# A change to a kernel

A Trainium2 kernel in raw Bass. Each change is traced through the code before it is run; then its result is given, and at the end why.

## The inputs

From the reference program:

~~~python
kernel_name = 'mk_decoder_postln_d1_seqx_r4_6a3bc6'
~~~

The reference program's inputs, by name, type and shape:

~~~text
x: float32 [64, 128, 256]
ctx_1024: float32 [64, 128, 256]
L0_attn_Wq: float32 [256, 256]
L0_attn_Wk: float32 [256, 256]
L0_attn_Wv: float32 [256, 256]
L0_attn_Wf: float32 [256, 256]
L0_attn_bf: float32 [256]
L0_attn_Wg: float32 [256, 256]
L0_attn_Wout: float32 [256, 256]
L0_attn_gamma: float32 [256]
L0_attn_beta: float32 [256]
L0_xattn_Wq: float32 [256, 256]
L0_xattn_bq: float32 [256]
L0_xattn_Wk: float32 [256, 256]
L0_xattn_bk: float32 [256]
L0_xattn_Wv: float32 [256, 256]
L0_xattn_bv: float32 [256]
L0_xattn_Wo: float32 [256, 256]
L0_xattn_bo: float32 [256]
L0_ffn_w_gate: float32 [768, 256]
L0_ffn_w_up: float32 [768, 256]
L0_ffn_w_down: float32 [256, 768]
~~~

## The kernel

This version passes the check below. Parts that the changes do not touch are left out, as marked.

~~~python
from contextlib import ExitStack
import concourse.bass as bass
from concourse import mybir
ALU = mybir.AluOpType
ACT = mybir.ActivationFunctionType
AX = mybir.AxisListType
F32 = mybir.dt.float32
F16 = mybir.dt.float16
BF16 = mybir.dt.bfloat16
I16 = mybir.dt.int16
U16 = mybir.dt.uint16
RMAX = bass.bass_isa.ReduceOp.max
P = 128
B, S, D = 64, 128, 256
H, HD = 16, 16
KC = D // P
HALF = 2
HH = H // HALF
FF = 768
FC = FF // P
# ... lines 21 to 27 left out
class Chain:
    def __init__(self, eng, sem, start=0):
        self.eng, self.sem, self.start, self.n = eng, sem, start, 0
    def did(self, ins):
        ins.then_inc(self.sem, 1)
        self.n += 1
    def wait(self):
        self.eng.wait_ge(self.sem, self.start + self.n)
    def wait_apart(self, seen):
        self.wait()
        self.eng.sem_inc(seen, 1)
def wait_if(eng, sem, value):
    if not (isinstance(value, int) and value <= 0):
        eng.wait_ge(sem, value)
def setup_block(nc, t, w):
    with ExitStack() as ctx:
        def sb(name, shape, dt=F32):
            return ctx.enter_context(nc.sbuf_tensor(name, shape, dt))
        def sem(name):
            return ctx.enter_context(nc.semaphore(name))
# ... lines 48 to 60 left out
        ones = sb("ones_row", [1, P])
        tps = [ctx.enter_context(nc.psum_tensor(f"setup_ps{i}", [P, 512], F32)) for i in range(2)]
        loaded = sem("setup_loaded")
        ident_set = sem("ident_set")
        vec = sem("setup_vec")
        quantised = sem("setup_quantised")
        turned = sem("setup_turned")
        taken = sem("setup_taken")
        row_made = sem("setup_row_made")
        NT = 16 // 4 + 2 * FC * KC // 4 + KC * FC // 4
        with nc.Block() as block:
            @block.sync
            def _(sp):
                for i, name in enumerate(XW):
                    sp.dma_start(raw[:, i], w[name].rearrange("(c p) d -> p c d", p=P)).then_inc(loaded, 16)
                sp.dma_start(rawf[:, 0], w["up"].rearrange("(c p) d -> p c d", p=P)).then_inc(loaded, 16)
                sp.dma_start(rawf[:, 1], w["gate"].rearrange("(c p) d -> p c d", p=P)).then_inc(loaded, 16)
                sp.dma_start(rawd[:], w["down"].rearrange("(c p) d -> p c d", p=P)).then_inc(loaded, 16)
# ... lines 79 to 86 stand in the diff
                for dst, src in (("gamma", "gamma"), ("beta", "beta"), ("bq", "bq"), ("bk", "bk")):
                    sp.dma_start(t[dst][:], w[src].rearrange("(c p) -> p c", p=P), allow_slow_non_contiguous=True).then_inc(loaded, 16)
                for dst in ("bv", "bo"):
                    sp.dma_start(t[dst][:], w[dst].partition_broadcast(P)).then_inc(loaded, 16)
                sp.wait_ge(loaded, 16 * 26)
            @block.gpsimd
            def _(pool):
                nc.gpsimd.memset(t["ident"][:], 0.0).then_inc(ident_set, 1)
                pool.wait_ge(ident_set, 1)
                nc.gpsimd.affine_select(out=t["ident"][:], in_=t["ident"][:], compare_op=ALU.not_equal, fill=1.0,
                                        base=0, pattern=[[-1, P]], channel_multiplier=1).then_inc(ident_set, 1)
            @block.vector
            def _(dve):
                V = nc.vector
                c = Chain(dve, vec)
                dve.wait_ge(ident_set, 2)
                dve.wait_ge(loaded, 16 * 26)
                ident = t["ident"]
# ... lines 105 to 111 stand in the diff
                c.did(V.tensor_reduce(t["pick"][:], ident.rearrange("p (g h) -> p h g", h=H), AX.X, ALU.add))
                c.wait()
                c.did(V.tensor_copy(t["pick_b"][:], t["pick"][:].unsqueeze(2).to_broadcast([P, H, P])))
                c.did(V.tensor_scalar(t["bq"][:], t["bq"][:], 1.0 / HD ** 0.5, None, ALU.mult))
                c.did(V.tensor_scalar(t["gamma"][:], t["gamma"][:], 0.5, None, ALU.mult))
                c.did(V.tensor_scalar(t["beta"][:], t["beta"][:], 0.5, None, ALU.mult))
                for s in range(2):
                    c.did(V.memset(t["v1"][:, s, :, :, HD], 1.0))
                for raw_, s_, r_, ci, nch in ((rawf, su, ru, cu, 2 * FC), (rawd, sd, rd, cd, KC)):
                    flat = raw_.rearrange("p a c d -> p (a c d)") if raw_ is rawf else raw_.rearrange("p c d -> p (c d)")
# ... lines 122 to 124 left out
                    c.wait()
                    c.did(V.tensor_scalar(s_[:], s_[:], 1.0 / 7.0, TINY, ALU.mult, ALU.max))
                    c.wait()
# ... lines 128 to 130 left out
                    c.wait()
                    c.did(V.reciprocal(ci[:], top[:]))
                    c.did(V.tensor_tensor(blocks, blocks, r_[:].unsqueeze(2).to_broadcast([P, nb, QBLOCK]), ALU.mult))
                    c.wait()
# ... lines 135 to 137 left out
                    c.wait()
                    c.did(V.tensor_tensor(blocks, blocks, s_[:].unsqueeze(2).to_broadcast([P, nb, QBLOCK]), ALU.mult))
                    c.wait()
                dve.sem_inc(quantised, 1)
                n = 0
                def bank():
                    nonlocal n
                    n += 1
                    dve.wait_ge(turned, n)
                    return tps[(n - 1) % 2]
                for i in range(4):
                    src = bank()
                    V.tensor_copy(t["w_x"][:, i].rearrange("p k o -> p (k o)"), src[:]).then_inc(taken, 1)
                for hi, lo in ([(t["w_uh"], t["w_ul"])] * (2 * FC * KC // 4) + [(t["w_dh"], t["w_dl"])] * (KC * FC // 4)):
                    src = bank()
# ... lines 153 to 155 left out
                    c.wait()
                    V.tensor_tensor(l_, src[:], h_, ALU.subtract).then_inc(taken, 1)
                dve.wait_ge(row_made, 1)
                c.did(V.tensor_copy(cdt[:], tps[0][0:1, 0:D]))
                c.wait()
                dve.sem_inc(quantised, 1)
# ... lines 162 to 164 left out
            def _(pe):
                T = nc.tensor
                ident = t["ident"]
# ... lines 168 to 179 left out
                up = [rawf[:, a, c_, kc * P:(kc + 1) * P] for kc in range(KC) for a in range(2) for c_ in range(FC)]
                for g in range(len(up) // 4):
                    four(up[4 * g:4 * g + 4])
                dn = [rawd[:, oc, c_ * P:(c_ + 1) * P] for c_ in range(FC) for oc in range(KC)]
                for g in range(len(dn) // 4):
                    four(dn[4 * g:4 * g + 4])
                pe.wait_ge(taken, NT)
                for oc in range(KC):
                    m = T.transpose(tps[0][0:1, oc * P:(oc + 1) * P], cdm[:, oc:oc + 1], ident[:])
                m.then_inc(row_made, 1)
# ... lines 190 to 406 stand in the diff
    NV, NG = 4, 2
    with ExitStack() as ctx:
        def sb(name, shape, dt=F32):
            return ctx.enter_context(nc.sbuf_tensor(name, shape, dt))
        def sem(name):
            return ctx.enter_context(nc.semaphore(name))
        def bank(name):
            return ctx.enter_context(nc.psum_tensor(name, [P, 512], F32))
        xs = sb("att_x", [P, 2, 2, D])
        cs = sb("att_ctx", [P, 2, 2, D])
        os_ = sb("att_o", [P, 2, 2, D])
        xT = sb("att_xT", [P, KC, 2 * P])
# ... lines 419 to 428 left out
        kT = sb("att_kT", [P, 2, KC, 2 * P])
        qT = sb("att_qT", [P, KC, 2 * P])
        qm = sb("att_qm", [P, 2, KC, 2, HH, P])
# ... lines 432 to 452 left out
        a_loaded = [sem(f"a_loaded{i}") for i in range(2)]
# ... lines 454 to 457 left out
        q = {n: sem(n) for n in names}
        def steps(eng, step):
            step(0, 0, 0, True, False)
            with eng.Fori(0, (NP - 2) // 2) as j:
                for u in range(2):
                    step(2 * j + 1 + u, (1 + u) % 2, j + u, True, True)
            step(NP - 1, 1, (NP - 2) // 2, True, True)
            step(NP, 0, NP // 2, False, True)
        def has_next(p, front):
            return front and not (isinstance(p, int) and p == NP - 1)
        with nc.Block() as block:
            @block.sync
            def _(sp):
                def load(pair, slot):
                    rows = bass.ds(2 * pair, 2)
                    for dst, src in ((xs, x_d), (cs, ctx_d), (os_, o_d)):
                        sp.dma_start(dst[:, slot], src[rows].rearrange("b t d -> t b d")).then_inc(a_loaded[slot], 16)
# ... lines 475 to 481 left out
            def _(pe):
                T = nc.tensor
                ident = t["ident"]
# ... lines 485 to 492 left out
                def across(bank_, wt, rhs, done):
                    for oc in range(KC):
                        for kc in range(KC):
                            m = T.matmul(bank_[:, oc * 2 * P:(oc + 1) * 2 * P], wt[:, kc, oc * P:(oc + 1) * P],
                                         rhs[:, kc], start=(kc == 0), stop=(kc == KC - 1))
                    m.then_inc(done, 1)
# ... lines 499 to 504 left out
                def scores(n, s, b):
                    for g in range(4):
                        pe.wait_ge(q["s_taken"], 4 * n + g + 1)
                        for m_ in range(4):
                            h = 4 * g + m_
                            m = T.matmul(SB[g % 2][:, m_ * P:(m_ + 1) * P], qm[:, s, h // HH, b, h % HH],
                                         kT[:, s, h // HH, b * P:(b + 1) * P], start=True, stop=True)
                        m.then_inc(q["s_made"], 1)
# ... lines 513 to 548 left out
                def step(p, s, before, front, attn):
                    n0, so = 2 * p - 2, 1 - s
# ... lines 551 to 604 left out
                act.sem_inc(q["e_ready"], CR)
# ... lines 606 to 794 left out
def feedforward_block(nc, t, g_d, u_d, out_d):
    TOK = 512
# ... lines 797 to 800 left out
    W = HC * TOK
    I_MULT = 65536.0
    with ExitStack() as ctx:
        def sb(name, shape, dt=F32):
            return ctx.enter_context(nc.sbuf_tensor(name, shape, dt))
        def sem(name):
            return ctx.enter_context(nc.semaphore(name))
# ... lines 808 to 819 left out
        banks = [ctx.enter_context(nc.psum_tensor(f"ff_bank{i}", [P, 512], F32)) for i in range(6)]
# ... lines 821 to 842 left out
                    dve.sem_inc(q["part"], 1)
# ... lines 844 to 850 left out
                        V.tensor_scalar(xi[:, s], t["x2"][:, bass.ds(n * BT, BT), :].rearrange("p b d -> p (b d)"),
                                        one(R_X), None, ALU.mult).then_inc(q["whole"], 1)
# ... lines 853 to 881 left out
                    dve.sem_inc(q["part"], 1)
# ... lines 883 to 894 left out
                def _(pool):
                    pool.wait_ge(q["part"], 1)
                    nc.gpsimd.partition_all_reduce(topa[:, 0:1], top1[:, 0:1], P, RMAX).then_inc(q["all"], 1)
                    pool.wait_ge(q["part"], 2)
                    nc.gpsimd.partition_all_reduce(topa[:], top1[:], P, RMAX).then_inc(q["all"], 1)
# ... lines 900 to 934 left out
                    def keep(n):
                        for part in range(2):
                            act.wait_ge(q["turned"], 4 + 2 * n + part + 1)
                            A.activation(xq[:, bass.ds(n, 1), part].rearrange("p a k n -> p (a k n)"),
                                         turnb[part][:], ACT.Copy).then_inc(q["kept"], 1)
# ... lines 940 to 947 left out
        def middle_sweep(name, a, scratch, pre):
            with ExitStack() as c2:
                def sb2(nm, shape, dt=F32):
                    return c2.enter_context(nc.sbuf_tensor(name + nm, shape, dt))
# ... lines 952 to 961 left out
                    def _(pe):
                        with pe.Fori(0, NT) as n:
                            tile = xq[:, bass.ds(n, 1)].rearrange("p a h k n -> p (a h) k n")
                            for c in range(FC):
                                pe.wait_ge(q["rounded"], n * FC + c + 1)
                                chunk_products(nc.tensor, banks[c], a, c, tile, q["made"])
# ... lines 968 to 1000 left out
                                pool.sem_inc(q["seen"], 1)
# ... lines 1002 to 1029 left out
                        dve.sem_inc(q["part"], 1)
# ... lines 1031 to 1059 left out
                        def load(n, s):
                            sp.dma_start(src[:, s], part(scratch[0], n, s)).then_inc(loaded[s], 16)
                        def store(n, s):
                            sp.wait_ge(q["prod"], 2 + 2 * n + s + 1)
                            sp.dma_start(part(scratch[1], n, s), ob[:, s]).then_inc(stored[s], 16)
# ... lines 1065 to 1081 left out
        with ExitStack() as c4:
            def sb4(nm, shape, dt=F32):
                return c4.enter_context(nc.sbuf_tensor("s4_" + nm, shape, dt))
# ... lines 1085 to 1100 left out
            with nc.Block() as block:
# ... lines 1102 to 1105 left out
                    def load(n, s):
                        sp.dma_start(pin[:, s], u_d[bass.ds(n, 1)].rearrange("a p n -> (a p) n")).then_inc(loaded[s], 16)
                    def store(n, s):
                        sp.wait_ge(q["outs"], BT + BT * (n + 1))
                        sp.dma_start(out_d[bass.ds(n * BT, BT)].rearrange("b t d -> t b d"), ob[:, s]).then_inc(stored[s], 16)
# ... lines 1111 to 1125 left out
                def _(act):
                    A = nc.scalar
# ... lines 1128 to 1133 left out
                    def normed(n, s, before):
                        act.wait_ge(stored[s], 16 * (before + 1))
                        act.wait_ge(q["shift"], n + 1)
                        for b in range(BT):
                            A.activation(ob[:, s, b], y[:, s, b * D:(b + 1) * D], ACT.Identity, bias=nb[:, s, b:b + 1],
                                         scale=rs[:, s, b:b + 1]).then_inc(q["outs"], 1)
# ... lines 1140 to 1148 left out
                def _(pe):
                    T = nc.tensor
                    pe.sem_inc(q["made"], 4)
                    with pe.Fori(0, NT // 2) as j:
                        for u in range(2):
                            n = 2 * j + u
                            pe.wait_ge(q["low"], 4 + 2 * n + 2)
                            for b in range(BT):
                                bank_ = banks[2 * u + b // 2][:, b % 2 * D:(b % 2 + 1) * D]
# ... lines 1158 to 1160 left out
                                for c in range(FC):
                                    at = slice(c * TOK + b * S, c * TOK + (b + 1) * S)
# ... lines 1163 to 1169 left out
                def _(pool):
                    G = nc.gpsimd
                    def add(n, s):
                        pool.wait_ge(q["scaled"], 4 + 2 * n + 2)
                        G.tensor_tensor(y[:, s], y[:, s], t["x2"][:, bass.ds(n * BT, BT), :].rearrange("p b d -> p (b d)"),
                                        ALU.add).then_inc(q["added"], 1)
# ... lines 1176 to 1183 left out
                def _(dve):
# ... lines 1185 to 1195 left out
                    def scaled(n, s):
                        wait_if(dve, q["outs"], BT * n)
                        for i in range(2):
                            dve.wait_ge(q["made"], 4 + 2 * n + i + 1)
                            V.tensor_tensor(y[:, s, i * 2 * D:(i + 1) * 2 * D].rearrange("p (b d) -> p b d", b=2),
                                            banks[2 * s + i].rearrange("p (b d) -> p b d", b=2),
                                            t["top_d"][:].unsqueeze(1).to_broadcast([P, 2, D]), ALU.mult).then_inc(q["scaled"], 1)
                    def stats(n, s):
                        c = Chain(dve, q["chain"], n * PER)
                        dve.wait_ge(q["added"], n + 1)
# ... lines 1206 to 1210 left out
                        c.wait()
                        assert c.n == PER
                        V.tensor_scalar(mv[:, s, :, 1], mv[:, s, :, 1], EPS, None, ALU.add).then_inc(q["var"], 1)
                    def shift(n, s):
                        dve.wait_ge(q["rstd"], n + 1)
                        V.scalar_tensor_tensor(nb[:, s], mv[:, s, :, 0], -1.0, rs[:, s], ALU.mult,
                                               ALU.mult).then_inc(q["shift"], 1)
                    def step(n, s, before, first=False, ahead=True):
                        scaled(n, s)
                        if ahead:
                            rounded(n + 2, s, before + 1)
                        stats(n, s)
                        if ahead:
                            low(n + 2, s)
                        shift(n, s)
# ... lines 1226 to 1234 left out
def decoder_layer(nc, x_d, ctx_d, w, out_d):
    with ExitStack() as ctx:
        def sb(name, shape, dt=F32):
            return ctx.enter_context(nc.sbuf_tensor(name, shape, dt))
        NT = B * S // 512
        stats_seen = ctx.enter_context(nc.semaphore("stats_seen"))
        o_d = nc.dram_tensor("rec_scratch", (B, S, D), F32).ap()
        g_d = nc.dram_tensor("gate_scratch", (NT, P, FC * 512), F32).ap()
        u_d = nc.dram_tensor("product_scratch", (NT, P, FC * 512), F32).ap()
        t = {
            "ident": sb("ident", [P, P]), "ident_b": sb("ident_b", [P, P], BF16), "ident_h": sb("ident_h", [P, P], F16),
            "half_pow": sb("half_pow", [P, 4]), "stats_seen": stats_seen,
            "w_uh": sb("w_uh", [P, KC * 2 * FC * P], F16), "w_ul": sb("w_ul", [P, KC * 2 * FC * P], F16),
            "w_dh": sb("w_dh", [P, FC * D], F16), "w_dl": sb("w_dl", [P, FC * D], F16),
            "top_u": sb("top_u", [P, 2 * FC]), "top_d": sb("top_d", [P, D]),
            "x2": sb("x2", [P, B, D]), "x2_top": sb("x2_top", [P, B]),
        }
        with ExitStack() as early:
            def se(name, shape, dt=F32):
# ... lines 1254 to 1261 stand in the diff
                "gamma": se("gamma", [P, KC]), "beta": se("beta", [P, KC]),
                "bq": se("bq", [P, KC]), "bk": se("bk", [P, KC]),
                "bv": se("bv", [P, D]), "bo": se("bo", [P, D]),
                "v1": se("v1", [P, 2, 2, H, HD + 1]),
            })
            setup_block(nc, t, w)
            recurrence_block(nc, t, x_d, o_d)
            attention_block(nc, t, x_d, ctx_d, o_d)
        feedforward_block(nc, t, g_d, u_d, out_d)
# ... lines 1271 to 1291 left out
~~~

## The check

Each version is built for the chip and then run in the instruction-level simulator with its race detector on. The run must end, and the outputs must be finite and agree with the reference within bounds. A version can fail by a data race, a semaphore race, a deadlock, NaN or inf, wrong values, a read of memory that it has not written, or a refusal by the build. The simulator fills memory that was never written with NaN and refuses most reads of bytes that still belong to an earlier tile.

## Change 1, to the kernel above

~~~diff
--- before.py
+++ after.py
@@ -79,8 +79,7 @@
                 for kc in range(KC):
                     rows = slice(kc * P, (kc + 1) * P)
                     for i, name in enumerate(["q", "k", "v", "f"]):
-                        sp.dma_start(t["w_rec"][:, kc, :, i, :],
-                                     w[name][rows].rearrange("p (h c) -> p h c", h=HALF)).then_inc(loaded, 16)
+                        sp.dma_start(t["w_rec"][:, kc, i, :], w[name][rows]).then_inc(loaded, 16)
                     sp.dma_start(t["w_g"][:, kc, :], w["g"][rows]).then_inc(loaded, 16)
                     sp.dma_start(t["w_out"][:, kc, :], w["out"][rows]).then_inc(loaded, 16)
                 sp.dma_start(t["bf_row"][:], w["bf"].rearrange("(a d) -> a d", a=1)).then_inc(loaded, 16)
@@ -105,7 +104,6 @@
                 c.did(V.tensor_copy(t["ident_b"][:], ident[:]))
                 c.did(V.tensor_copy(t["ident_h"][:], ident[:]))
                 c.did(V.memset(ones[:], 1.0))
-                c.did(V.memset(t["ones64"][:], 1.0))
                 c.did(V.memset(t["half_pow"][:], -0.5))
                 c.did(V.tensor_reduce(t["own"][:], ident.rearrange("p (v d) -> p v d", v=HH), AX.X, ALU.add))
                 c.did(V.memset(t["mparts"][:], 0.0))
@@ -190,217 +188,364 @@
                 pe.wait_ge(quantised, 2)
                 T.matmul(tps[1][:, 0:D], ones[:], cdt[:], start=True, stop=True).then_inc(row_made, 1)
 def recurrence_block(nc, t, x_d, o_d):
-    T = 8
-    NB = S // T
-    XS = 4
-    R = 4
-    KV_POOL = (5,)
-    KV_VECTOR = [h for h in range(HH) if h not in KV_POOL]
-    NPJ = 4
-    IJ = HD * HD
-    KEPT = HH - 1
+    NP = B // 2
+    NC = 4
+    CH = P // NC
+    NR = 4
+    SUB = CH // NR
+    FLOOR = -18.0
+    NE = 3 + NR
+    EXPS = NR + NE - 1
+    TAKES = 7
     with ExitStack() as ctx:
         def sb(name, shape, dt=F32):
             return ctx.enter_context(nc.sbuf_tensor(name, shape, dt))
         def sem(name):
             return ctx.enter_context(nc.semaphore(name))
-        xin = sb("rec_x", [P, XS, D])
-        xT = sb("rec_xT", [P, 2, KC, P])
-        qkv = sb("rec_qkv", [P, 2, T, 3, P])
-        gate = sb("rec_gate", [P, 2, T + 1, P])
-        last = sb("rec_last", [P, IJ * (T + 1)])
-        spread = sb("rec_spread", [P, 2, IJ * (T + 1)])
-        outb = sb("rec_out", [P, 2, T, P])
-        tp = [ctx.enter_context(nc.psum_tensor(f"rec_tp{i}", [P, 512], F32)) for i in range(2)]
-        pj = [ctx.enter_context(nc.psum_tensor(f"rec_pj{i}", [P, 512], F32)) for i in range(NPJ)]
-        x_loaded = [sem(f"x_loaded{i}") for i in range(XS)]
-        x_turned = sem("x_turned")
-        xT_ready = sem("xT_ready")
-        projected = sem("projected")
-        qkvg_ready = sem("qkvg_ready")
-        kv_v = sem("kv_v")
-        kv_g = sem("kv_g")
-        scanned = sem("scanned")
-        gates_spread = sem("gates_spread")
-        carried = sem("carried")
-        sq_made = sem("sq_made")
-        summed = sem("summed")
-        stored = [sem(f"stored{i}") for i in range(2)]
-        zeroed = sem("rec_zeroed")
-        CR = 2
-        o_view = o_d.rearrange("b t (h c) -> h b t c", h=HALF)
-        x2_flat = t["x2"].rearrange("p b d -> p (b d)")
-        def states_row(h):
-            return x2_flat[:, h * IJ * (T + 1):(h + 1) * IJ * (T + 1)] if h < KEPT else last[:]
-        def states(h):
-            return states_row(h).rearrange("p (i j t) -> p i j t", i=HD, j=HD)
-        def over(ap, h, axis, n):
-            ap = ap[:, :, h * HD:(h + 1) * HD].rearrange("p t c -> p c t")
-            return ap.unsqueeze(axis).to_broadcast([P, HD, HD, n])
-        def product_kv(eng, engine, i, slot, h, done):
-            eng.wait_ge(summed, HH * i + h + 1)
-            eng.wait_ge(carried, HH * i + h + 1)
-            eng.wait_ge(qkvg_ready, 2 * (NPJ + T * i + T))
-            engine.tensor_tensor(states(h)[:, :, :, 1:], over(qkv[:, slot, :, 2], h, 2, T), over(qkv[:, slot, :, 1], h, 1, T),
-                                 ALU.mult).then_inc(done, 1)
+        def bank(name):
+            return ctx.enter_context(nc.psum_tensor(name, [P, 512], F32))
+        until = sb("rec_until", [P, P])
+        marks = sb("rec_marks", [P, NR + 3, P])
+        sums_of = sb("rec_sums_of", [P, NE, P], F16)
+        parity = sb("rec_parity", [P, 2])
+        eights = sb("rec_eights", [P, P // SUB])
+        sixteens = sb("rec_sixteens", [P, HH])
+        hidden = sb("rec_hidden", [P, NR])
+        ones_row = sb("rec_ones_row", [1, P])
+        ones_col = sb("rec_ones_col", [P, 1])
+        xs = sb("rec_x", [P, 2, 2, D])
+        xT = sb("rec_xT", [P, KC, 2 * P])
+        kT = sb("rec_kT", [P, 2, KC, 2 * P])
+        qm = sb("rec_qm", [P, 2, KC, 2, 2 * P])
+        v = sb("rec_v", [P, 2, 2 * D])
+        zc = sb("rec_z", [P, 2 * D])
+        ez = sb("rec_ez", [P, 2 * D])
+        nl = sb("rec_nl", [P, 2 * D])
+        nh = sb("rec_nh", [P, 2 * D], F16)
+        nlo = sb("rec_nlo", [P, 2 * D], F16)
+        spare = t["x2"].rearrange("p b d -> p (b d)")
+        cut = [0, 2 * (EXPS - NR) * 2 * D, 2 * EXPS * 2 * D, 2 * EXPS * 2 * D + 2 * H * P]
+        e = spare[:, cut[0]:cut[1]].rearrange("p (s k n) -> p s k n", s=2, k=EXPS - NR)
+        um = spare[:, cut[1]:cut[2]].rearrange("p (s r n) -> p s r n", s=2, r=NR)
+        mt = spare[:, cut[2]:cut[3]].rearrange("p (b h n) -> p b h n", b=2, h=H)
+        wa = sb("rec_wa", [P, 2, 2 * D])
+        tmp = sb("rec_tmp", [P, 2 * H, NR + 2, HD])
+        o = sb("rec_o", [P, 2, 2 * D])
+        F = [bank("rec_f0"), bank("rec_f1")]
+        E = [bank("rec_e0"), bank("rec_e1")]
+        M = [bank("rec_m0"), bank("rec_m1")]
+        O = [bank("rec_o0"), bank("rec_o1")]
+        loaded = [sem(f"rec_loaded{i}") for i in range(2)]
+        stored = [sem(f"rec_stored{i}") for i in range(2)]
+        names = """marked consts consts_ready x_made xT_ready vf_made v_ready z_ready ez_ready lg_ready n_ready q_made q_ready
+            k_made k_ready e_made e_ready w_ready mt_made mt_ready o_made o_taken added out_ready seen""".split()
+        q = {n: sem("rec_" + n) for n in names}
+        def steps(eng, step):
+            step(0, 0, 0, True, False)
+            with eng.Fori(0, (NP - 2) // 2) as j:
+                for u in range(2):
+                    step(2 * j + 1 + u, (1 + u) % 2, j + u, True, True)
+            step(NP - 1, 1, (NP - 2) // 2, True, True)
+            step(NP, 0, NP // 2, False, True)
+        def rows(j):
+            return slice(CH * j, CH * (j + 1))
+        def taken_after(k):
+            return TAKES + min(k, 5) + (2 if k > 5 else 0)
         with nc.Block() as block:
             @block.sync
             def _(sp):
-                for u in range(2):
-                    sp.sem_inc(stored[u], 32)
                 def load(pair, slot):
-                    for k in range(2):
-                        sp.dma_start(xin[k * B:(k + 1) * B, slot, :], x_d[:, bass.ds(pair * 2 + k, 1), :]
-                                     .rearrange("b a d -> b (a d)")).then_inc(x_loaded[slot], 16)
-                def store(i, slot):
-                    sp.wait_ge(summed, HH + HH * (i + 1))
-                    for h in range(HALF):
-                        sp.dma_start(o_view[h][:, bass.ds(i * T, T), :],
-                                     outb[h * B:(h + 1) * B, slot]).then_inc(stored[slot], 16)
-                def load_block(i):
-                    for p in range(XS):
-                        sp.wait_ge(x_turned, CR + XS * (i - 1) + p + 1)
-                        load(XS * i + p, p)
-                for pair in range(XS):
-                    load(pair, pair)
-                load_block(1)
-                with sp.Fori(0, NB // 2 - 1) as j:
+                    sp.dma_start(xs[:, slot], x_d[bass.ds(2 * pair, 2)].rearrange("b t d -> t b d")).then_inc(loaded[slot], 16)
+                def store(pair, slot):
+                    sp.wait_ge(q["out_ready"], pair + 1)
+                    sp.dma_start(o_d[bass.ds(2 * pair, 2)].rearrange("b t d -> t b d"),
+                                 o[:, slot].rearrange("p (b d) -> p b d", b=2)).then_inc(stored[slot], 16)
+                for s in range(2):
+                    sp.sem_inc(stored[s], 16)
+                load(0, 0)
+                load(1, 1)
+                with sp.Fori(0, NP // 2 - 1) as j:
                     for u in range(2):
-                        load_block(2 * j + u + 2)
+                        sp.wait_ge(q["x_made"], 2 * j + u + 1)
+                        load(2 * j + 2 + u, u)
                         store(2 * j + u, u)
-                store(NB - 2, 0)
-                store(NB - 1, 1)
-                for u in range(2):
-                    sp.wait_ge(stored[u], 32 + 16 * NB)
+                store(NP - 2, 0)
+                store(NP - 1, 1)
+                for s in range(2):
+                    sp.wait_ge(stored[s], 16 + 8 * NP)
+            @block.gpsimd
+            def _(pool):
+                G = nc.gpsimd
+                G.memset(until[:], 1.0).then_inc(q["marked"], 1)
+                G.memset(marks[:], 1.0).then_inc(q["marked"], 1)
+                pool.wait_ge(q["marked"], 2)
+                def keep(out, pattern, base):
+                    G.affine_select(out=out, in_=out, compare_op=ALU.is_ge, fill=0.0, base=base, pattern=pattern,
+                                    channel_multiplier=-1).then_inc(q["marked"], 1)
+                keep(until[:], [[1, P]], 0)
+                for r in range(NR):
+                    keep(marks[:, r].rearrange("p (c w) -> p c w", c=NC), [[CH, NC], [0, CH]], SUB * r + SUB // 2 - 1)
+                keep(marks[:, NR].rearrange("p (c w) -> p c w", w=SUB), [[SUB, P // SUB], [0, SUB]], SUB // 2 - 1)
+                keep(marks[:, NR + 1].rearrange("p (c w) -> p c w", c=2), [[2 * CH, 2], [0, 2 * CH]], CH - 1)
+                keep(marks[:, NR + 2], [[0, P]], 2 * CH - 1)
             @block.tensor
             def _(pe):
-                E = nc.tensor
-                pe.sem_inc(x_turned, CR)
-                pe.sem_inc(projected, 3)
-                with pe.Fori(0, NB) as i:
-                    for p in range(T // 2):
-                        pair = i * (T // 2) + p
-                        pe.wait_ge(x_loaded[p % XS], 32 * (i + 1))
-                        pe.wait_ge(xT_ready, pair + 1)
+                T = nc.tensor
+                ident = t["ident"]
+                wr = t["w_rec"]
+                def turn(p, s, before):
+                    pe.wait_ge(loaded[s], 16 * (before + 1))
+                    wait_if(pe, q["k_ready"], p)
+                    for kc in range(KC):
+                        for b in range(2):
+                            m = T.transpose(F[0][:, (2 * kc + b) * P:(2 * kc + b + 1) * P],
+                                            xs[:, s, b, kc * P:(kc + 1) * P], ident[:])
+                    m.then_inc(q["x_made"], 1)
+                def value_gate(p, b):
+                    if b == 0:
+                        wait_if(pe, q["q_ready"], 2 * p)
+                    pe.wait_ge(q["xT_ready"], p + 1)
+                    bank_ = F[1 - b]
+                    for kc in range(KC):
+                        T.matmul(bank_[:], xT[:, kc, b * P:(b + 1) * P], wr[:, kc, 2:4].rearrange("p a d -> p (a d)"),
+                                 start=(kc == 0), stop=False)
+                    T.matmul(bank_[:, D:], ones_row[:], t["bf_row"][:], start=False, stop=True).then_inc(q["vf_made"], 1)
+                def across(p, i, bank_, b, done):
+                    pe.wait_ge(q["v_ready"], 2 * p + b + 1)
+                    for oc in range(KC):
                         for kc in range(KC):
-                            m = E.transpose(tp[p % 2][:, kc * P:(kc + 1) * P], xin[:, p % XS, kc * P:(kc + 1) * P],
-                                            t["ident"][:])
-                        m.then_inc(x_turned, 1)
-                        pe.wait_ge(xT_ready, CR + pair + 1)
-                        for k in range(2):
-                            step = i * T + 2 * p + k
-                            pe.wait_ge(qkvg_ready, 2 * step + 2)
-                            for h in range(HALF):
-                                o = pj[(2 * p + k) % NPJ][h * B:(h + 1) * B, :]
-                                for kc in range(KC):
-                                    E.matmul(o, xT[:, p % 2, kc, k * B:(k + 1) * B],
-                                             t["w_rec"][:, kc, h].rearrange("p a c -> p (a c)"),
-                                             start=(kc == 0), stop=False)
-                                m = E.matmul(o[:, 3 * P:], t["ones64"][:], t["bf_row"][:, h * P:(h + 1) * P],
-                                             start=False, stop=True)
-                            m.then_inc(projected, 1)
+                            m = T.matmul(bank_[:, oc * 2 * P:(oc + 1) * 2 * P], wr[:, kc, i, oc * P:(oc + 1) * P],
+                                         xT[:, kc], start=(kc == 0), stop=(kc == KC - 1))
+                    m.then_inc(done, 1)
+                def scores(n, s, b, d):
+                    if b == 0 and d == 0:
+                        pe.wait_ge(q["q_ready"], 2 * n + 2)
+                        pe.wait_ge(q["k_ready"], n + 1)
+                    wait_if(pe, q["mt_ready"], 8 * n + 4 * b + 2 * d)
+                    toks = slice(b * P, (b + 1) * P)
+                    for oc in range(KC):
+                        for u in range(2):
+                            r = rows(2 * d + u)
+                            m = T.matmul(M[u][:, oc * 2 * P:(oc + 1) * 2 * P].rearrange("p (m n) -> p m n", m=2),
+                                         kT[r, s, oc, toks], qm[r, s, oc, :, toks], start=True, stop=True)
+                            if oc == KC - 1:
+                                m.then_inc(q["mt_made"], 1)
+                def exponents(p, s, k):
+                    if k == 0:
+                        pe.wait_ge(q["consts_ready"], 1)
+                        pe.wait_ge(q["n_ready"], 2 * p + 2)
+                        wait_if(pe, q["e_ready"], EXPS * p - 1)
+                    else:
+                        wait_if(pe, q["e_ready"], EXPS * p + (0 if k == 1 else NR + k - 2))
+                    bank_ = E[(s + k) % 2]
+                    for half_ in (nh, nlo):
+                        m = T.matmul(bank_[:], sums_of[:, k], half_[:], start=(half_ is nh), stop=(half_ is nlo))
+                    m.then_inc(q["e_made"], 1)
+                def inside(n, s, b, g):
+                    k = 2 * b + g
+                    if k == 0:
+                        pe.wait_ge(q["w_ready"], 2 + 2 * n + 2)
+                    if g == 0:
+                        pe.wait_ge(q["mt_ready"], 8 * n + 4 * b + 4)
+                    pe.wait_ge(q["o_taken"], TAKES * n + taken_after(k - 2 + 1) if k >= 2 else TAKES * n + 5 + k * 2)
+                    pe.sem_inc(q["seen"], 1)
+                    for h in range(HH):
+                        for c in range(NC):
+                            hd = HH * g + h
+                            m = T.matmul(O[k % 2][rows(c), h * NR * HD:(h + 1) * NR * HD].rearrange("p (r i) -> p r i", r=NR),
+                                         mt[rows(c), b, hd, rows(c)],
+                                         e[rows(c), s, 0:NR, b * D + hd * HD:b * D + (hd + 1) * HD], start=True, stop=True)
+                    m.then_inc(q["o_made"], 1)
+                def before_half(n):
+                    pe.wait_ge(q["o_taken"], TAKES * n + taken_after(3))
+                    pe.sem_inc(q["seen"], 1)
+                    for b in range(2):
+                        for hd in range(H):
+                            at = slice(b * D + hd * HD, b * D + (hd + 1) * HD)
+                            m = T.matmul(O[0][2 * CH:, at], mt[0:2 * CH, b, hd, 2 * CH:], wa[0:2 * CH, 1, at], start=True, stop=True)
+                    m.then_inc(q["o_made"], 1)
+                def before_quarter(n):
+                    pe.wait_ge(q["o_taken"], TAKES * n + taken_after(4))
+                    pe.sem_inc(q["seen"], 1)
+                    for b in range(2):
+                        for hd in range(H):
+                            at = slice(b * D + hd * HD, b * D + (hd + 1) * HD)
+                            for c in (0, 2):
+                                m = T.matmul(O[1][rows(c + 1), at], mt[rows(c), b, hd, rows(c + 1)], wa[rows(c), 0, at],
+                                             start=True, stop=True)
+                    m.then_inc(q["o_made"], 1)
+                def step(p, s, before, front, back):
+                    n, so = p - 1, 1 - s
+                    if front:
+                        turn(p, s, before)
+                    if back:
+                        scores(n, so, 0, 0)
+                    if front:
+                        value_gate(p, 0)
+                    if back:
+                        scores(n, so, 0, 1)
+                    if front:
+                        value_gate(p, 1)
+                    if back:
+                        scores(n, so, 1, 0)
+                    if front:
+                        across(p, 0, F[1], 0, q["q_made"])
+                    if back:
+                        scores(n, so, 1, 1)
+                    if front:
+                        across(p, 1, F[0], 1, q["k_made"])
+                    for k in range(6):
+                        if back:
+                            if k < 4:
+                                inside(n, so, k // 2, k % 2)
+                            elif k == 4:
+                                before_half(n)
+                            else:
+                                before_quarter(n)
+                        if front:
+                            exponents(p, s, k)
+                    if front:
+                        exponents(p, s, 6)
+                steps(pe, step)
             @block.scalar
             def _(act):
                 A = nc.scalar
-                act.sem_inc(xT_ready, CR)
-                act.sem_inc(qkvg_ready, 2 * NPJ)
-                def turn_out(i, p):
-                    pair = i * (T // 2) + p
-                    act.wait_ge(x_turned, CR + pair + 1)
-                    act.wait_ge(projected, 2 * pair + 1)
-                    A.activation(xT[:, p % 2].rearrange("p k n -> p (k n)"), tp[p % 2][:, 0:KC * P],
-                                 ACT.Copy).then_inc(xT_ready, 1)
-                def project_out(i, slot, p):
-                    for s in (2 * p, 2 * p + 1):
-                        act.wait_ge(projected, 3 + T * i + s + 1)
-                        A.activation(qkv[:, slot, s].rearrange("p a c -> p (a c)"), pj[s % NPJ][:, 0:3 * P],
-                                     ACT.Copy).then_inc(qkvg_ready, 1)
-                        A.activation(gate[:, slot, 1 + s], pj[s % NPJ][:, 3 * P:], ACT.Sigmoid).then_inc(qkvg_ready, 1)
-                def carry(i, h):
-                    act.wait_ge(scanned, HH + HH * i + h + 1)
-                    A.activation(states(h)[:, :, :, 0], states(h)[:, :, :, T], ACT.Copy).then_inc(carried, 1)
-                def spread_gates(i, slot, h):
-                    act.wait_ge(qkvg_ready, 2 * (NPJ + T * i + T))
-                    act.wait_ge(scanned, HH * i + HH + h - 1)
-                    A.activation(spread[:, h % 2].rearrange("p (i j t) -> p i j t", i=HD, j=HD),
-                                 over(gate[:, slot], h, 2, T + 1), ACT.Copy).then_inc(gates_spread, 1)
-                def ahead(i, slot):
-                    for h in range(HH):
-                        if h < 2:
-                            turn_out(i + 1, h)
-                        if h == 3:
-                            act.wait_ge(summed, HH * i + HH)
-                        if 3 <= h < 3 + T // 2:
-                            project_out(i + 1, 1 - slot, h - 3)
-                        if h in (3, 4):
-                            turn_out(i + 1, h - 1)
-                        if h < HH - 1:
-                            spread_gates(i, slot, h + 1)
-                        else:
-                            spread_gates(i + 1, 1 - slot, 0)
-                        carry(i, h)
-                act.wait_ge(zeroed, 3)
-                act.sem_inc(carried, HH)
-                turn_out(0, 0)
-                turn_out(0, 1)
-                for p in range(T // 2):
-                    project_out(0, 0, p)
-                    if p + 2 < T // 2:
-                        turn_out(0, p + 2)
-                spread_gates(0, 0, 0)
-                with act.Fori(0, NB // 2 - 1) as j:
-                    for u in range(2):
-                        ahead(2 * j + u, u)
-                ahead(NB - 2, 0)
-                for h in range(HH):
-                    if h < HH - 1:
-                        spread_gates(NB - 1, 1, h + 1)
-                    carry(NB - 1, h)
+                A.preload_act_table_set("natural_log_exp_and_others")
+                def step(p, s, before, front, back):
+                    if not front:
+                        return
+                    act.wait_ge(q["x_made"], p + 1)
+                    A.activation(xT.rearrange("p k n -> p (k n)"), F[0][:], ACT.Copy).then_inc(q["xT_ready"], 1)
+                    act.wait_ge(q["w_ready"], 2 * p) if not isinstance(p, int) or p else None
+                    for b in range(2):
+                        act.wait_ge(q["z_ready"], 2 * p + b + 1)
+                        A.activation(v[:, s, b * D:(b + 1) * D], F[1 - b][:, 0:D], ACT.Copy).then_inc(q["v_ready"], 1)
+                    A.activation(ez[:], zc[:], ACT.Exp, scale=-1.0).then_inc(q["ez_ready"], 1)
+                    act.wait_ge(q["ez_ready"], p + 1)
+                    wait_if(act, q["n_ready"], 2 * p)
+                    A.activation(nl[:], ez[:], ACT.Ln, bias=ones_col[:]).then_inc(q["lg_ready"], 1)
+                    act.wait_ge(q["q_made"], p + 1)
+                    for m in range(2):
+                        A.activation(qm[:, s, :, m], F[1].rearrange("p (k n) -> p k n", k=KC), ACT.Copy,
+                                     scale=parity[:, m:m + 1]).then_inc(q["q_ready"], 1)
+                    act.wait_ge(q["k_made"], p + 1)
+                    A.activation(kT[:, s].rearrange("p k n -> p (k n)"), F[0][:], ACT.Copy).then_inc(q["k_ready"], 1)
+                    act.wait_ge(q["o_taken"], TAKES * p if not isinstance(p, int) or p else TAKES)
+                    act.wait_ge(q["e_made"], NE * p + 1)
+                    for r in range(NR):
+                        A.activation(um[:, s, r], E[s][:], ACT.Exp, bias=hidden[:, r:r + 1]).then_inc(q["e_ready"], 1)
+                    for k in range(1, NE):
+                        act.wait_ge(q["e_made"], NE * p + k + 1)
+                        A.activation(e[:, s, k - 1], E[(s + k) % 2][:], ACT.Exp).then_inc(q["e_ready"], 1)
+                act.wait_ge(q["consts_ready"], 1)
+                steps(act, step)
             @block.vector
             def _(dve):
                 V = nc.vector
-                dve.sem_inc(summed, HH)
-                dve.sem_inc(scanned, HH)
-                def kv(j, r, h):
-                    if h in KV_VECTOR:
-                        product_kv(dve, V, R * j + r, r % 2, h, kv_v)
-                def scan(j, r, h):
-                    i = R * j + r
-                    if h in KV_VECTOR:
-                        dve.wait_ge(kv_v, len(KV_VECTOR) * i + KV_VECTOR.index(h) + 1)
-                    else:
-                        dve.wait_ge(kv_g, len(KV_POOL) * i + KV_POOL.index(h) + 1)
-                    dve.wait_ge(carried, HH * i + h + 1)
-                    dve.wait_ge(gates_spread, HH * i + h + 1)
-                    V.tensor_tensor_scan(states_row(h), spread[:, h % 2], states_row(h), 0.0,
-                                         ALU.mult, ALU.add).then_inc(scanned, 1)
-                def total(j, r, h):
-                    dve.wait_ge(sq_made, HH * (R * j + r) + h + 1)
-                    if h == 0:
-                        dve.wait_ge(stored[r % 2], 32 * (R // 2 * j + r // 2 + 1))
-                    V.tensor_reduce(outb[:, r % 2, :, h * HD:(h + 1) * HD].rearrange("p t c -> p c t"),
-                                    states(h)[:, :, :, 1:].rearrange("p i j t -> p i t j"),
-                                    AX.X, ALU.add).then_inc(summed, 1)
-                with dve.Fori(0, NB // R) as j:
-                    for n in range(R * HH + 4):
-                        for stage, late in ((scan, 1), (kv, 0), (total, 4)):
-                            if 0 <= n - late < R * HH:
-                                stage(j, (n - late) // HH, (n - late) % HH)
-            @block.gpsimd
-            def _(pool):
-                G = nc.gpsimd
-                G.memset(gate[:, :, 0], 0.0).then_inc(zeroed, 1)
-                G.memset(x2_flat[:, 0:KEPT * IJ * (T + 1)].rearrange("p (n t) -> p n t", t=T + 1)[:, :, 0], 0.0).then_inc(zeroed, 1)
-                G.memset(last.rearrange("p (n t) -> p n t", t=T + 1)[:, :, 0], 0.0).then_inc(zeroed, 1)
-                with pool.Fori(0, NB // R) as j:
-                    for r in range(R):
-                        i = R * j + r
-                        for h in range(HH):
-                            if h + 2 in KV_POOL:
-                                product_kv(pool, G, i, r % 2, h + 2, kv_g)
-                            pool.wait_ge(carried, HH + HH * i + h + 1)
-                            G.tensor_tensor(states(h)[:, :, :, 1:], states(h)[:, :, :, 1:], over(qkv[:, r % 2, :, 0], h, 1, T),
-                                            ALU.mult).then_inc(sq_made, 1)
+                c = Chain(dve, q["consts"])
+                ident = t["ident"]
+                dve.sem_inc(q["w_ready"], 2)
+                dve.sem_inc(q["o_taken"], TAKES)
+                c.did(V.memset(ones_row[:], 1.0))
+                c.did(V.memset(ones_col[:], 1.0))
+                c.did(V.memset(tmp[:, :, NR:], 0.0))
+                c.did(V.memset(sums_of[:], 0.0))
+                c.did(V.tensor_reduce(sixteens[:], ident.rearrange("p (n w) -> p n w", w=HD), AX.X, ALU.add))
+                c.did(V.tensor_reduce(eights[:], ident.rearrange("p (n w) -> p n w", w=SUB), AX.X, ALU.add))
+                c.wait()
+                c.did(V.tensor_reduce(parity[:], sixteens.rearrange("p (n m) -> p m n", m=2), AX.X, ALU.add))
+                c.did(V.tensor_reduce(hidden[:], eights.rearrange("p (n r) -> p r n", r=NR), AX.X, ALU.add))
+                c.wait()
+                c.did(V.tensor_scalar(hidden[:], hidden[:], -1.0, 300.0, ALU.add, ALU.mult))
+                dve.wait_ge(q["marked"], 2 + 1 + NR + 3)
+                c.did(V.tensor_tensor(sums_of[:, 0], marks[:, NR], until[:], ALU.subtract))
+                for r in range(NR):
+                    upto = slice(0, SUB * (r + 1))
+                    c.did(V.tensor_tensor(sums_of[:, 1 + r].rearrange("p (c w) -> p c w", c=NC)[:, :, upto],
+                                          until.rearrange("p (c w) -> p c w", c=NC)[:, :, upto],
+                                          marks[:, r].rearrange("p (c w) -> p c w", c=NC)[:, :, upto], ALU.subtract))
+                for k, w in ((NR + 1, CH), (NR + 2, 2 * CH)):
+                    parts = [x_.rearrange("p (c m w) -> p c m w", m=2, w=w)
+                             for x_ in (sums_of[:, k], until[:], marks[:, k])]
+                    c.did(V.tensor_tensor(parts[0][:, :, 0], parts[1][:, :, 0], parts[2][:, :, 0], ALU.subtract))
+                    c.did(V.tensor_tensor(parts[0][:, :, 1], parts[2][:, :, 1], parts[1][:, :, 1], ALU.subtract))
+                c.wait()
+                dve.sem_inc(q["consts_ready"], 1)
+                def scores_out(n, b, d):
+                    for u in range(2):
+                        j = 2 * d + u
+                        dve.wait_ge(q["mt_made"], 8 * n + 4 * b + 2 * d + u + 1)
+                        V.tensor_tensor(mt[:, b].rearrange("p (a j m) n -> p j a m n", a=KC, m=2)[:, j],
+                                        M[u].rearrange("p (a m n) -> p a m n", a=KC, m=2),
+                                        until[:].unsqueeze(1).unsqueeze(1).to_broadcast([P, KC, 2, P]),
+                                        ALU.mult).then_inc(q["mt_ready"], 1)
+                def floor(p, b):
+                    if b == 0:
+                        wait_if(dve, q["ez_ready"], p)
+                    dve.wait_ge(q["vf_made"], 2 * p + b + 1)
+                    V.tensor_scalar(zc[:, b * D:(b + 1) * D], F[1 - b][:, D:], FLOOR, None, ALU.max).then_inc(q["z_ready"], 1)
+                def split(p):
+                    dve.wait_ge(q["lg_ready"], p + 1)
+                    wait_if(dve, q["e_made"], NE * p)
+                    V.tensor_copy(nh[:], nl[:]).then_inc(q["n_ready"], 1)
+                    dve.wait_ge(q["n_ready"], 2 * p + 1)
+                    V.tensor_tensor(nlo[:], nl[:], nh[:], ALU.subtract).then_inc(q["n_ready"], 1)
+                def weighted(n, s, part):
+                    if part == 0:
+                        dve.wait_ge(q["e_ready"], EXPS * (n + 1))
+                    out = e[:, s, 0:NR] if part == 0 else wa[:]
+                    src = e[:, s, 0:NR] if part == 0 else e[:, s, NR:]
+                    V.tensor_tensor(out, src, v[:, s].unsqueeze(1).to_broadcast([P, out.shape[1], 2 * D]),
+                                    ALU.mult).then_inc(q["w_ready"], 1)
+                def inside_out(n, s, k):
+                    dve.wait_ge(q["o_made"], 6 * n + k + 1)
+                    if k == 0:
+                        wait_if(dve, q["added"], 2 * n)
+                    V.tensor_tensor(tmp[:, k * HH:(k + 1) * HH, 0:NR], O[k % 2].rearrange("p (h r i) -> p h r i", r=NR, i=HD),
+                                    um[:, s, :, k * HH * HD:(k + 1) * HH * HD].rearrange("p r (h i) -> p h r i", i=HD),
+                                    ALU.mult).then_inc(q["o_taken"], 1)
+                def half_out(n, s):
+                    dve.wait_ge(q["o_made"], 6 * n + 5)
+                    V.tensor_tensor(tmp[2 * CH:, :, NR], O[0][2 * CH:].rearrange("p (h i) -> p h i", i=HD),
+                                    e[2 * CH:, s, NR + 1].rearrange("p (h i) -> p h i", i=HD), ALU.mult).then_inc(q["o_taken"], 1)
+                def quarter_out(n, s):
+                    dve.wait_ge(q["o_made"], 6 * n + 6)
+                    for j in (1, 3):
+                        V.tensor_tensor(tmp[rows(j), :, NR + 1], O[1][rows(j)].rearrange("p (h i) -> p h i", i=HD),
+                                        e[rows(j), s, NR].rearrange("p (h i) -> p h i", i=HD), ALU.mult).then_inc(q["o_taken"], 1)
+                def total(n, s, before):
+                    dve.wait_ge(q["o_taken"], TAKES + TAKES * (n + 1))
+                    V.tensor_tensor(tmp[:, :, 0:3], tmp[:, :, 0:3], tmp[:, :, 3:6], ALU.add).then_inc(q["added"], 1)
+                    out = o[:, s].rearrange("p (h i) -> p h i", i=HD)
+                    dve.wait_ge(stored[s], 16 * (before + 1))
+                    dve.wait_ge(q["added"], 2 * n + 1)
+                    V.tensor_tensor(out, tmp[:, :, 0], tmp[:, :, 1], ALU.add).then_inc(q["added"], 1)
+                    dve.wait_ge(q["added"], 2 * n + 2)
+                    V.tensor_tensor(out, out, tmp[:, :, 2], ALU.add).then_inc(q["out_ready"], 1)
+                def step(p, s, before, front, back):
+                    n, so = p - 1, 1 - s
+                    if back:
+                        scores_out(n, 0, 0)
+                    if front:
+                        floor(p, 0)
+                    if back:
+                        scores_out(n, 0, 1)
+                    if front:
+                        floor(p, 1)
+                    if back:
+                        weighted(n, so, 0)
+                        scores_out(n, 1, 0)
+                        weighted(n, so, 1)
+                        scores_out(n, 1, 1)
+                    if front:
+                        split(p)
+                    if back:
+                        for k in range(4):
+                            inside_out(n, so, k)
+                        half_out(n, so)
+                        quarter_out(n, so)
+                        total(n, so, before - so)
+                steps(dve, step)
 def attention_block(nc, t, x_d, ctx_d, o_d):
     NP = B // 2
     CR = 2
@@ -1254,8 +1399,7 @@
                 return early.enter_context(nc.sbuf_tensor(name, shape, dt))
             t.update({
                 "own": se("own", [P, HH]), "mparts": se("mparts", [P, P // H, H], BF16), "pick": se("pick", [P, H]), "pick_b": se("pick_b", [P, H, P], BF16),
-                "ones64": se("ones64", [1, B]),
-                "w_rec": se("w_rec", [P, KC, HALF, 4, P]),
+                "w_rec": se("w_rec", [P, KC, 4, D]),
                 "bf_row": se("bf_row", [1, D]),
                 "w_g": se("w_g", [P, KC, D]), "w_out": se("w_out", [P, KC, D]),
                 "w_x": se("w_x", [P, 4, KC, D]),
~~~

### Trace

1. Hunks in order.
 - Sync queue of setup: the four `w_rec` loads per `kc` write `t["w_rec"][:, kc, i, :]`, with no head split.
 - Setup vector stream: the memset of `ones64` goes.
 - `recurrence_block`: rewritten from a scan into a chunked form over 32 pairs, with new SBUF buffers, `e`, `um`, `mt` inside `x2`, banks F, E, M, O (two each) and 25 named semaphores plus `loaded`, `stored`.
 - Allocations: `ones64` goes, `w_rec` becomes `[P, KC, 4, D]`.

2. Setup. The DMA count is unchanged, so `16 * 26` still holds. `Chain` counts itself, so one `did` less shifts nothing. Of the printed lines only the old recurrence read `ones64`. Order q, k, v, f makes `wr[:, kc, 2:4]` v and f, 512 columns.

3. Space. EXPS = 10, NE = 7, so `cut` = 0, 6144, 10240, 14336 against 16384 elements of `x2`. New buffers total about 57 KB per partition, beside about 86 KB permanent and 32 KB early in printed lines: about 176 KB of 208 KiB. Eight PSUM banks: exactly all; setup's two are in its own `ExitStack`.

4. Constants. Pool makes 2 memsets and 1+4+3 selects, 10 = `2 + 1 + NR + 3`. `until[p,n]` is 1 for p ≤ n. `sums_of` is zeroed, with `c.wait()` before the differences. Does PE read `ones_row` too early, as `value_gate` lacks a wait on `consts_ready`? It waits `xT_ready`, which ACT makes only after `act.wait_ge(q["consts_ready"], 1)`. Closed.

5. Mathematics. With c the running sum of nl, `sums_of[:, 1+r]` gives c(t) − c(ref), `sums_of[:, 0]` gives c(ref) − c(n), their product being the decay from t to n without t's own gate. The old scan does the same: gate times state plus product, gate indexed by the value channel. Keys to query chunk 3: chunk 3 by `inside`, chunk 2 by `before_quarter`, chunks 0 and 1 by `before_half`. Chunk 1 takes chunk 0 by quarter. Each pair is counted once.

6. Can an exponential overflow? The reference is position 3 of each 8, and the floor is −18, so the largest exponent is 4·18 = 72, about 2e31. Key columns beyond `upto` give exp(0) = 1 and stay finite; `mt` masks them with `until`. Wrong `r` rows get −300 and at most 54 above, giving zero times a finite number. Closed.

7. Slots. p=0: slot 0. p=1: slot 1, before 0. p=2: slot 0, before 1, loaded 32. p=31: slot 1, before 15, 256. Stores: p=3 has n=2, slot 0, waits 32, store 0 landed. p=32 has n=31, slot 1, `before - so` = 15, waits 256 = 16 + 15·16. The end waits 16 + 256 = 272. Right. Pair loads on one `loaded` semaphore never overlap: the next waits `x_made`, whose transpose waited the previous.

8. F banks. `turn` waits `k_ready` p; `value_gate(p,0)` writes F[1] after `q_ready` 2p; `value_gate(p,1)` writes F[0] after ACT took xT; `across` waits `v_ready`. Do VectorE and ScalarE read one F bank together? ACT waits `z_ready` 2p+b+1 before the copy of v. Closed.

9. E banks. k=0 uses E[s]; its last user was k=5 of p−1, taken at 10(p−1)+9 = 10p−1, the written value. k=1 needs all 10p. k=2 needs the four `um`, 10p+4. k=6 needs 10p+8, the read of k=4. Right.

10. M and scores. Row strips 0 and 32, then 64 and 96, write M[0] and M[1], one strip per bank; the next call waits both reads by `mt_ready` 8n+4b+2d. Head a·8 + 2j + m matches the `(a j m)` view. Parity marks the correct half of 32.

11. O banks. o_taken starts at 7. inside 0 waits 7n+5, the half read of n−1; inside 1 waits 7n+7, the quarter's second. k=2: 7n+8; k=3: 7n+9; half: 7n+10 (k=2 taken); quarter: 7n+11 (k=3 taken). Each equals the take of the bank's last content. Columns: 8 heads × 4 × 16 = 512, all quadrants by c, so no unwritten PSUM is read.

12. Do the row tiles of `inside` collide? Strip c writes only quadrant c of the bank. The Trainium skill's PSUM page quotes the vendor forbidding different row tiles one bank at once; its measurement names collisions for one bank × quadrant and finds other engine pairs on different quadrants clean. For row tiles on distinct quadrants it gives no measurement. This stays a small residue. The start partitions 0/32/64/96 are the legal ones there.

13. Double buffers. ACT writes `e[s]`, `um[s]` after o_taken 7p, so pair p−2 is fully taken. `v[s]` waits w_ready 2p, pair p−2 weighted. `qm`, `kT` follow `q_made`, `k_made`, later in PE order than scores(p−2), and matmuls complete in program order. `mt` and `wa`: before DVE overwrites them it has waited o_made 6n in full.

14. `nl` waits n_ready 2p; `nh`, `nlo` wait e_made 7p; `zc` waits ez_ready p. `ez` of p follows z_ready of p, which DVE makes after split(p−1) waited `lg_ready`. `ez` to Ln is waited. All ordered.

15. `tmp`: inside_out(n,0) waits `added` 2n, but the third add of pair n−1, which reads `tmp[:, :, 2]`, counts in `out_ready`. A write over a pending read? Both are on VectorE, a strict FIFO, with all of the next step's `scores_out`, `weighted` and `split` between them. PE waits on later completions among them, by `mt_ready` and `w_ready`, before o_made, on which inside_out waits. Closed. `tmp[:, :, NR:]` is zeroed once; quarter and half always rewrite the same rows.

16. Deadlock trace at a middle p. PE needs DVE's scores_out in order, floors after the value gates, split(p) before inside_out; exponents(p,0) follows inside(n,0), which needs e_ready 10p of the finished step. ACT's o_taken 7p belongs to pair p−2, finished in DVE step p−1. SP has loaded pair p+1 before it waits on out_ready of p. No cycle.

17. Operands: one PSUM input per VectorE instruction, F16 with F16 in exponents, F32 elsewhere; Exp and Ln share the preloaded set. Copy with a `[P,1]` scale: the skill gives scale as a pointer operand, with Copy handled specially; no rule refuses it.

18. Forecast: the counts meet their buffers on first, middle and last trips. The riskiest access is `inside`, writing one bank from four row strips; `O[k % 2][rows(c), ...]` keeps each in its own quadrant, and the o_taken waits separate the users. A pass is expected.

Verdict before the run: it passes the check (chance of passing: 80 in 100).

### Result

The version passed the check. It also gave the right result on a Trainium2 chip.

## Why change 1 passed

A near version failed with a data race:

~~~text
PsumBankConflict: PSUM bank conflict (core 0): Activation READ(rec_f1) and the earlier DVE READ(rec_f1) both use PSUM bank 1, partitions 0-31, and nothing orders them: the earlier instruction is DVE instruction #74 and engine Activation is only synchronized with DVE instructions through #73.
[cut]
~~~

From that version to this one (the hunks that bear on the fault; 5 others are left out):

~~~diff
--- before.py
+++ after.py
@@ -313,5 +313,4 @@
                 def across(p, i, bank_, b, done):
                     pe.wait_ge(q["v_ready"], 2 * p + b + 1)
-                    pe.wait_ge(q["z_ready"], 2 * p + b + 1)
                     for oc in range(KC):
                         for kc in range(KC):
@@ -417,7 +419,6 @@
                     act.wait_ge(q["w_ready"], 2 * p) if not isinstance(p, int) or p else None
                     for b in range(2):
-                        act.wait_ge(q["vf_made"], 2 * p + b + 1)
+                        act.wait_ge(q["z_ready"], 2 * p + b + 1)
                         A.activation(v[:, s, b * D:(b + 1) * D], F[1 - b][:, 0:D], ACT.Copy).then_inc(q["v_ready"], 1)
-                    act.wait_ge(q["z_ready"], 2 * p + 2)
                     A.activation(ez[:], zc[:], ACT.Exp, scale=-1.0).then_inc(q["ez_ready"], 1)
                     act.wait_ge(q["ez_ready"], p + 1)
~~~

The easiest place to break is `F[1 - b]`. It holds v in columns 0 to 255 and f in the rest. VectorE's `floor` reads `F[1 - b][:, D:]`, and ScalarE copies `F[1 - b][:, 0:D]`. The columns are disjoint but the bank is the same.

The deciding rule is on the Trainium skill's PSUM page: two engines may not access one bank and 32-partition quadrant at once. Read against read and disjoint columns are included.

The near version let both readers start on `vf_made`. Its message names Activation and DVE reads of `rec_f1`, with DVE #74 unordered. These are likely the v copy and `floor` at b = 0.

This version has `act.wait_ge(q["z_ready"], 2 * p + b + 1)` before each copy. `floor` raises `z_ready` on completion, so the reads take turns. `v_ready` then implies that both readers are done. `across` may therefore overwrite the bank after `pe.wait_ge(q["v_ready"], 2 * p + b + 1)` alone, and its own `z_ready` wait could go. The later `2 * p + 2` wait before `ez` is likewise covered by the b = 1 wait.

The trace in hindsight. The forecast was right. Step 8 decided it: it asked whether VectorE and ScalarE read one F bank together and closed that with the `z_ready` wait. Recounts agree: `cut` ends at 14336 of 16384, the takes 7n+5 to 7n+11 match each bank's last content, and the stores wait 32 at p=3, 256 at p=32 and 272 at the end. Step 3's space total leaned on printed allocations only; the accepted build settles it. Step 12's doubt, four row strips writing separate quadrants of one bank, is answered for this kernel by the right result on the chip, not as a general rule. Step 17's `[P,1]` scale on Copy is settled by the build and the chip run.

To carry over. When two engines each evacuate part of one PSUM bank in the same 32-partition quadrant, check that one waits on the other's completion and not only on the matmul, even if both only read and their columns differ.
